# A change to a kernel

A Trainium2 kernel in raw Bass for eight cores. Each change is traced through the code before it is run; then its result is given, and at the end why.

## The inputs

From the reference program:

~~~python
kernel_name = 'mk_adaln_d2_jaxref_r8_97a993'
~~~

The reference program's inputs, by name, type and shape, before any split over the cores:

~~~text
L0_attn_seq: float32 [2, 1024, 128]
L0_attn_g_norm: float32 [128]
L0_attn_W_qkv: float32 [128, 3072]
L0_attn_W_out: float32 [1024, 128]
L0_attn_pm: float32 [2, 16, 16, 64]
L0_ffn_gate_w: float32 [64, 128]
L0_ffn_gate_bias: float32 [64]
L0_ffn_Wg: float32 [64, 88, 128]
L0_ffn_Wu: float32 [64, 88, 128]
L0_ffn_Wd: float32 [64, 128, 88]
L0_ffn_Sg: float32 [176, 128]
L0_ffn_Su: float32 [176, 128]
L0_ffn_Sd: float32 [128, 176]
L0_c: float32 [2, 128]
L0_wmod: float32 [128, 768]
L1_attn_norm_w: float32 [128]
L1_attn_op_w: float32 [128, 128]
L1_attn_op_b: float32 [128]
L1_attn_f_in_w: float32 [514, 64]
L1_attn_f_conv_w: float32 [384, 4]
L1_attn_f_conv_b: float32 [384]
L1_attn_f_dt_bias: float32 [2]
L1_attn_f_A_log: float32 [2]
L1_attn_f_D: float32 [2]
L1_attn_f_gnorm_w: float32 [128]
L1_attn_f_outp_w: float32 [64, 128]
L1_attn_b_in_w: float32 [514, 64]
L1_attn_b_conv_w: float32 [384, 4]
L1_attn_b_conv_b: float32 [384]
L1_attn_b_dt_bias: float32 [2]
L1_attn_b_A_log: float32 [2]
L1_attn_b_D: float32 [2]
L1_attn_b_gnorm_w: float32 [128]
L1_attn_b_outp_w: float32 [64, 128]
L1_ffn_w_router: float32 [128, 16]
L1_ffn_b_router: float32 [16]
L1_ffn_w1: float32 [512, 128]
L1_ffn_b1: float32 [512]
L1_ffn_w2: float32 [128, 512]
L1_ffn_b2: float32 [128]
L1_c: float32 [2, 128]
L1_wmod: float32 [128, 768]
~~~

## The kernel

This version passes the check below. Parts that the changes do not touch are left out, as marked.

~~~python
from contextlib import ExitStack
import numpy as np
import concourse.bass as bass
from concourse import mybir
F32 = mybir.dt.float32
F32R = mybir.dt.float32r
BF16 = mybir.dt.bfloat16
ALU = mybir.AluOpType
ACT = mybir.ActivationFunctionType
AX = mybir.AxisListType
P = 128
CORES, SPLIT_BATCH = 8, 2
BATCH, SEQ = 1, 1024
QUARTERS = CORES // SPLIT_BATCH
OWN = SEQ // QUARTERS
TOK = BATCH * SEQ
TILES = TOK // P
BLK = 256
# ... lines 19 to 23 left out
KEYS = SEG + PM
# ... lines 25 to 27 left out
QG = 4
UNITS = (ITER // P) * HEADS // QG
EXPERTS, FF, GROUPS, TOPG = 64, 88, 8, 4
GSIZE = EXPERTS // GROUPS
CHUNKS = EXPERTS * FF // P + 2
HD = 64
CONVPAD = 6
BLOCKS16, FBLK, FTOP = 16, 32, 4
# ... lines 36 to 40 left out
    def sb(name, shape, dt=F32):
        return ctx.enter_context(nc.sbuf_tensor(prefix + name, shape, dt))
# ... lines 43 to 47 left out
    def sem(name):
        return ctx.enter_context(nc.semaphore(prefix + name))
    return sb, ps, sem
def stage_start(nc, d, g):
    with ExitStack() as ctx:
        _, _, sem = alloc(nc, ctx)
        s_x, s_pad = sem("g_x"), sem("g_pad")
# ... lines 55 to 76 left out
        sb, ps, sem = alloc(nc, ctx)
# ... lines 78 to 237 left out
    a.maskb, a.identb = sb("maskb", [P, QG * KEYS], BF16), sb("identb", [P, P], BF16)
# ... lines 239 to 248 left out
def stage_attention(nc, d, g, a):
    with ExitStack() as ctx:
        sb, ps, sem = alloc(nc, ctx)
# ... lines 252 to 255 left out
        S = sb("S", [P, 2, 2, ITER])
# ... lines 257 to 261 left out
        PR = sb("PR", [P, 4, QG, KEYS])
        PT = sb("PT", [KEYS, 4, QG, P])
# ... lines 264 to 272 left out
        s_sc, s_mx, s_nm, s_exp, s_sum, s_rc, s_pr = (sem("a_" + n) for n in ("sc", "mx", "nm", "exp", "sum", "rc", "pr"))
        s_tr, s_ptev, s_av, s_oev, s_y, s_yev = (sem("a_" + n) for n in ("tr", "ptev", "av", "oev", "y", "yev"))
# ... lines 275 to 285 left out
        wo, pmk, maskb, identb, V = a.wo, a.pmk, a.maskb, a.identb, a.V
# ... lines 287 to 301 left out
        def _(pe):
            def scores(it, par, u):
# ... lines 304 to 307 left out
                bank = s_bank[:, u % 2, 0:QG * KEYS]
# ... lines 309 to 557 left out
RING, AHEAD, TBS = 4, 2, 2
# ... lines 559 to 564 left out
def stage_route(nc, d, g, r, e):
    with ExitStack() as ctx:
        sb, ps, sem = alloc(nc, ctx)
        gate, gbias = r.gate, r.gbias
        shape = [P, TILES, EXPERTS]
        HALF = TILES // 2
# ... lines 571 to 574 left out
        T8 = sb("T8", [P, TILES, 8])
        GM = sb("GM", [P, TILES, GROUPS])
        WS, WR = sb("WS", [P, TILES]), sb("WR", [P, TILES])
        RH = sb("RH", [P, TILES, EXPERTS], F32R)
        SP = sb("SP", [P, TILES, 2, EXPERTS])
        lg = ps.banks("lg", 2, HALF * EXPERTS).rearrange("p h (t e) -> p h t e", t=HALF)
        rt = ps("rt", [P, 2, 4, P])
        s_lg, s_sig, s_v, s_tr, s_ev, s_hl = (sem("r_" + n) for n in ("lg", "sig", "v", "tr", "ev", "hl"))
# ... lines 583 to 701 left out
def stage_experts(nc, d, g, e):
# ... lines 703 to 706 left out
    with ExitStack() as ctx:
        sb, ps, sem = alloc(nc, ctx)
        W, WH, WL = e.W, e.WH, e.WL
# ... lines 710 to 792 left out
        def _(act):
# ... lines 794 to 799 left out
            def high(U, j):
# ... lines 801 to 803 left out
                nc.scalar.activation(HHh[:, j, :], HH[:, j, :], ACT.Copy).then_inc(s_hi, 1)
            def take_sums(half):
                act.wait_ge(s_down, (half + 1) * CHUNKS * TBS)
                for tb in range(TBS):
                    nc.scalar.activation(g.Y[:, cols(half, tb)], acc[:, tb, :], ACT.Copy).then_inc(s_out, 1)
# ... lines 809 to 854 left out
        sb, _, _ = alloc(nc, ctx)
        g.RT = sb("RT", [P, TOK], F32R)
        g.Hh, g.Hl = sb("Hh", [P, TOK], F32R), sb("Hl", [P, TOK], F32R)
        _, ps, sem = alloc(nc, ctx)
# ... lines 859 to 869 left out
def mamba_loads(d, g, sb, sem):
# ... lines 871 to 880 left out
    for b in range(BATCH):
        t0, blocks = b * SEQ, (b + 1) * SEQ // BLK
# ... lines 883 to 889 left out
def stage_mamba_project(nc, g, m):
    with ExitStack() as ctx:
        sb, ps, sem = alloc(nc, ctx)
# ... lines 893 to 904 left out
        s_pad, s_wc, s_dt, s_v, s_act, s_job, s_ev, s_sum = (
            sem("p_" + n) for n in ("pad", "wc", "dt", "v", "act", "job", "ev", "sum"))
# ... lines 907 to 910 left out
        def blocks(eng, body):
# ... lines 912 to 954 left out
        def _(act):
            act.sem_inc(s_ev, 4)
            act.wait_ge(s_wc, 1)
            nc.scalar.activation(wch[:, :, :, :], wc[:, :, :, :], ACT.Copy).then_inc(s_wch, 1)
            act.wait_ge(s_pad, 5)
            for b in range(BATCH):
                act.wait_ge(m.s_u2[b], 64)
                for dr in range(DIRS):
                    nc.scalar.activation(U2h[:, dr, b, :], U2[:, dr, b, :], ACT.Copy).then_inc(s_u2h, 1)
# ... lines 964 to 1021 left out
def stage_mamba_scan(nc, g, m):
    SEQS, STEPS, SLOTS = DIRS * BATCH, SEQ // P, 4
    with ExitStack() as ctx:
        sb, ps, sem = alloc(nc, ctx)
# ... lines 1026 to 1038 left out
        (s_z, s_cp, s_ar, s_t, s_d, s_ed, s_bt, s_gm, s_dx, s_ds, s_mt, s_y, s_y1, s_y2, s_h1, s_h2, s_yt, s_yev) = (
            sem("s_" + n) for n in ("z", "cp", "ar", "t", "d", "ed", "bt", "gm", "dx", "ds", "mt", "y", "y1", "y2", "h1",
# ... lines 1041 to 1044 left out
        def tile(i, q):
            dr, b = q // BATCH, q % BATCH
            return i + b * STEPS if dr == 0 else i * -1 + (b * STEPS + STEPS - 1)
# ... lines 1048 to 1065 left out
        def _(act):
            nc.scalar.preload_act_table(ACT.Exp)
            def copy(i, q, U):
                if not early(U, SLOTS):
                    act.wait_ge(s_y, U - (SLOTS - 1))
                nc.scalar.activation(CP[:, U % SLOTS, :, :], m.XBC[:, q // BATCH, :, at(i, q)], ACT.Copy).then_inc(s_cp, 1)
            def body(i, q, U):
# ... lines 1073 to 1079 left out
                if not early(U, SLOTS):
                    act.wait_ge(s_mt, U - (SLOTS - 1))
                    act.wait_ge(s_y, U - (SLOTS - 1))
                nc.scalar.activation(ED[:, U % SLOTS, :, :], d_ps[:, q % 2, 0:2, :], ACT.Exp).then_inc(s_ed, 1)
                nc.scalar.activation(BT[:, U % SLOTS, :], d_ps[:, q % 2, 2, :], ACT.Copy).then_inc(s_bt, 1)
            def take_y(i, q, U):
                act.wait_ge(s_yt, U + 1)
                nc.scalar.activation(m.YB[:, q // BATCH, at(i, q)], yt_ps[:, q % 2, 0, :], ACT.Copy).then_inc(s_yev, 1)
# ... lines 1088 to 1093 left out
        def _(pool):
# ... lines 1095 to 1102 left out
            def body(i, q, U):
# ... lines 1104 to 1108 left out
                if not early(U):
                    pool.wait_ge(s_y, U - 1)
# ... lines 1111 to 1113 left out
        def _(pe):
# ... lines 1115 to 1128 left out
            def phase2(i, q, U):
                k = q % 2
                pe.wait_ge(s_mt, U + 1)
# ... lines 1132 to 1140 left out
                nc.tensor.matmul(y_ps[:, k, 2, :], BT[:, U % SLOTS, :], DS[:, k, :, :], start=True, stop=True).then_inc(s_y, 1)
# ... lines 1142 to 1161 left out
        def _(dve):
            nc.vector.memset(HST[:, :, :, :], 0.0).then_inc(s_z, 1)
            def body(i, q, U):
# ... lines 1165 to 1167 left out
                if not early(U):
                    dve.wait_ge(s_y, U - 1)
# ... lines 1170 to 1175 left out
                nc.vector.tensor_tensor(MT[:, k, :, :], ED[:, U % SLOTS, :, :], GM[:, k, :].unsqueeze(1).broadcast_to([P, 2, P]),
                                        ALU.mult).then_inc(s_mt, 1)
                if not early(U, 1):
                    result(*back(i, q, 1), U - 1)
            def result(i, q, U):
                k = q % 2
                dve.wait_ge(s_y, U + 1)
# ... lines 1183 to 1194 left out
def stage_mamba_output(nc, g, m):
    with ExitStack() as ctx:
        sb, ps, sem = alloc(nc, ctx)
# ... lines 1198 to 1253 left out
        def _(act):
# ... lines 1255 to 1263 left out
            def take_cat(n):
                blk = n // 2
                if n % 2:
# ... lines 1267 to 1269 left out
                    nc.scalar.activation(CAT[:, blk % 2, :], cat_ps[:, blk % 2, :], ACT.Copy).then_inc(s_cc, 1)
            steps((square, 0), (root, 1), (take_cat, 3))
        @block.gpsimd
        def _(pool):
# ... lines 1274 to 1277 left out
            def diagonal(n):
# ... lines 1279 to 1281 left out
                nc.gpsimd.tensor_tensor(DL[:, n % 2, :, :], g.ident[:, :].unsqueeze(1).broadcast_to([P, TB, P]),
                                        RL[:, n, :].unsqueeze(2).broadcast_to([P, TB, P]), ALU.mult).then_inc(s_dl, 1)
            steps((gate, 0), (diagonal, 2))
        @block.vector
        def _(dve):
# ... lines 1287 to 1290 left out
            def inverse(n):
# ... lines 1292 to 1299 left out
                nc.vector.tensor_tensor(DH[:, n % 2, :, :], g.ident[:, :].unsqueeze(1).broadcast_to([P, TB, P]),
                                        RH[:, n, :].unsqueeze(2).broadcast_to([P, TB, P]), ALU.mult).then_inc(s_r, 1)
# ... lines 1302 to 1316 left out
        sb, _, _ = alloc(nc, ctx)
# ... lines 1318 to 1327 left out
    f.wr, f.br = sb("wr", [P, BLOCKS16]), sb("br", [P, BLOCKS16])
    f.w1, f.b1, f.w2 = sb("w1", [P, HID1]), sb("b1", [P, HID1 // P]), sb("w2", [P, HID1 // P, P])
    f.w1h, f.w1l = (sb(n, [P, HID1], F32R) for n in ("w1h", "w1l"))
    f.sel, f.identb = sb("fsel", [BLOCKS16, HID1], BF16), sb("fidentb", [P, P], BF16)
    return f, [(f.wr[:, :], d["wr"]), (f.br[:, :], d["br"]), (f.w1[:, :], d["w1T"]), (f.b1[:, :], d["b1"]),
               (f.w2[:, :, :], d["w2T"]), (f.sel[:, :], d["self"]), (f.identb[:, :], d["identb"])]
def stage_ffn(nc, g, f, out):
    CH = HID1 // P
    with ExitStack() as ctx:
        sb, ps, sem = alloc(nc, ctx)
        wr, br, b1, w2, sel, identb = f.wr, f.br, f.b1, f.w2, f.sel, f.identb
        Hh, Hl = sb("fHh", [P, TOK], F32R), sb("fHl", [P, TOK], F32R)
        shape = [P, TILES, BLOCKS16]
        V, MX, SM, RC = sb("fV", shape), sb("fMX", [P, TILES]), sb("fSM", [P, TILES]), sb("fRC", [P, TILES])
        PA, PR = sb("PA", [P, TILES, BLOCKS16 + FTOP]), sb("fPR", [P, TILES, BLOCKS16 + FTOP])
        T8, MK = sb("fT8", [P, TILES, 8]), sb("MK", shape, BF16)
        MKT = sb("MKT", [BLOCKS16, TOK], BF16)
        HR = sb("HR", [P, CH, TOK])
        lg = ps("flg", [P, 512])
        mt_ps = ps("mt_ps", [BLOCKS16, 8, P], BF16)
        h_ps, y_ps = ps.banks("fh", 4, BLK), ps.banks("fy", 2, BLK)
        s_lg, s_v, s_exp, s_mt, s_mev, s_h, s_hr, s_mb, s_hm, s_y, s_yb, s_x, s_out = (
            sem("f_" + n) for n in ("lg", "v", "exp", "mt", "mev", "h", "hr", "mb", "hm", "y", "yb", "x", "out"))
# ... lines 1351 to 1355 left out
        def _(sp):
            sp.wait_ge(s_x, BLKS + QUARTERS)
# ... lines 1358 to 1360 left out
        def _(pe):
# ... lines 1362 to 1364 left out
            mm.then_inc(s_lg, 1)
            for J in range(JOBS):
                if J >= 4:
                    pe.wait_ge(s_hr, BLKS + J - 3)
                pe.wait_ge(s_v, J // CH + 1)
# ... lines 1370 to 1374 left out
            for half in range(BATCH):
                if half:
                    pe.wait_ge(s_mev, 1)
                for t in range(8):
                    mm = nc.tensor.transpose(mt_ps[:, t, :], MK[:, 8 * half + t, :], identb[:, :])
                mm.then_inc(s_mt, 1)
            for J in range(JOBS + 1):
                if J < JOBS:
                    pe.wait_ge(s_mev, J // (JOBS // BATCH) + 1)
                    if J == 0:
                        pe.wait_ge(s_hr, BLKS + JOBS)
                    if J >= 2:
                        pe.wait_ge(s_hm, J - 1)
                    nc.tensor.matmul(h_ps[:, 2 + J % 2, :], sel[:, (J % CH) * P:(J % CH + 1) * P], MKT[:, cols(J // CH)],
                                     start=True, stop=True).then_inc(s_mb, 1)
                if J >= 1:
                    K = J - 1
                    b, c = K // CH, K % CH
                    pe.wait_ge(s_hm, K + 1)
# ... lines 1394 to 1396 left out
                    if c == CH - 1:
                        mm.then_inc(s_y, 1)
        @block.scalar
        def _(act):
            nc.scalar.preload_act_table(ACT.Exp)
            for b in range(BLKS):
                nc.scalar.activation(Hh[:, cols(b)], g.H[:, cols(b)], ACT.Copy).then_inc(s_hr, 1)
            for J in range(JOBS):
                if J == 4:
                    act.wait_ge(s_v, BLKS + 3)
                    nc.scalar.activation(V[:, :, :], V[:, :, :], ACT.Exp).then_inc(s_exp, 1)
                act.wait_ge(s_h, J + 1)
                nc.scalar.activation(HR[:, J % CH, cols(J // CH)], h_ps[:, J % 4, :], ACT.Relu,
                                     bias=b1[:, J % CH:J % CH + 1]).then_inc(s_hr, 1)
            for half in range(BATCH):
                act.wait_ge(s_mt, half + 1)
                nc.scalar.activation(MKT[:, half * SEQ:(half + 1) * SEQ].rearrange("e (t k) -> e t k", t=8),
                                     mt_ps[:, :, :], ACT.Copy).then_inc(s_mev, 1)
            for b in range(BLKS):
                act.wait_ge(s_y, b + 1)
                nc.scalar.activation(g.Y[:, cols(b)], y_ps[:, b % 2, :], ACT.Identity, bias=g.vec["b2"]).then_inc(s_yb, 1)
        @block.vector
        def _(dve):
# ... lines 1420 to 1426 left out
            for b in range(BLKS):
                dve.wait_ge(s_hr, b + 1)
                step(nc.vector.tensor_tensor(Hl[:, cols(b)], g.H[:, cols(b)], Hh[:, cols(b)], ALU.subtract), wait=False)
            over = lambda t: t[:, :].unsqueeze(2).broadcast_to(shape)
            dve.wait_ge(s_lg, 1)
# ... lines 1432 to 1438 left out
            dve.wait_ge(s_exp, 1)
# ... lines 1440 to 1442 left out
            for t in range(TILES):
                step(nc.vector.max(T8[:, t, :], PA[:, t, :]), wait=(t == TILES - 1))
            for t in range(TILES):
                step(nc.vector.match_replace(PR[:, t, :], T8[:, t, :], PA[:, t, :], -1.0), wait=(t == TILES - 1))
            step(nc.vector.tensor_scalar(MK[:, :, :], PR[:, :, 0:BLOCKS16], -1.0, None, ALU.is_equal))
            assert n == FFN_STEPS, n
            for J in range(JOBS):
                at = HR[:, J % CH, cols(J // CH)]
                dve.wait_ge(s_mb, J + 1)
                dve.wait_ge(s_hr, BLKS + J + 1)
                nc.vector.tensor_tensor(at, at, h_ps[:, 2 + J % 2, :], ALU.mult).then_inc(s_hm, 1)
            for b in range(BLKS):
                batch = b * BLK // SEQ
                dve.wait_ge(s_yb, b + 1)
                nc.vector.scalar_tensor_tensor(out=g.X[:, cols(b)], in0=g.Y[:, cols(b)],
                                               scalar=g.mod[:, 1, 5, batch:batch + 1], in1=g.X[:, cols(b)],
                                               op0=ALU.mult, op1=ALU.add).then_inc(s_x, 1)
            for q in range(QUARTERS):
                dve.wait_ge(s_x, BLKS + q)
                quarter = g.X[:, q * OWN:(q + 1) * OWN]
                if q == 0:
                    nc.vector.tensor_scalar(g.H[:, 0:OWN], quarter, g.mine[:, 0:1], None, ALU.mult).then_inc(s_x, 1)
                else:
                    nc.vector.scalar_tensor_tensor(out=g.H[:, 0:OWN], in0=quarter, scalar=g.mine[:, q:q + 1],
                                                   in1=g.H[:, 0:OWN], op0=ALU.mult, op1=ALU.add).then_inc(s_x, 1)
# ... lines 1468 to 1471 left out
        sb, _, _ = alloc(nc, ctx)
# ... lines 1473 to 1496 left out
WIN = OWN + 2 * HALO
WT = 88
WTILES = WIN // WT
# ... lines 1500 to 1511 left out
def window_start(d, g, nc, w, a):
    n = SPAN
    sb, sem = a.sb, a.sem
# ... lines 1515 to 1520 left out
    s_x, s_c, s_id, s_vec, s_silu, s_first, s_dve, s_one = (
# ... lines 1522 to 1524 left out
    def sync_program(sp):
        sp.dma_start(a.X0[:, :], d["x_span"]).then_inc(s_x, 16)
        sp.dma_start(g.center[:, :], d["center"]).then_inc(s_x, 16)
# ... lines 1528 to 1534 left out
        sp.dma_start(a.identb[:, :], d["identb"]).then_inc(a.s_mask, 16)
# ... lines 1536 to 1564 left out
    def tensor_program(pe):
# ... lines 1566 to 1579 left out
        pe.wait_ge(s_x, 32)
        nc.tensor.matmul(d_ps, g.center[:, :], a.X0[:, :], start=True, stop=True).then_inc(s_d, 1)
# ... lines 1582 to 1624 left out
    a.sb, a.sem = sb, sem
# ... lines 1626 to 1629 left out
    a.mask, a.identb = sb("amask", [P, 2 * KEYS + HALO_KEYS + PM], BF16), sb("identb", [P, P], BF16)
# ... lines 1631 to 1641 left out
def window_attention(nc, g, w, a, e, prefetch):
    STEPS, QUARTER, HALO_STEP, RING = 9, 4, 7, 3
# ... lines 1644 to 1651 left out
    HK = HALO_KEYS + PM
    with ExitStack() as ctx:
        sb, _, sem = alloc(nc, ctx, "own_")
        TURNS = 4
        T, S = sb("T", [P, TURNS, SPAN]), sb("S", [P, TURNS, SPAN])
# ... lines 1657 to 1660 left out
        PR, PT = sb("PR", [P, RING, QG * KEYS]), sb("PT", [HK, RING, QG, P])
# ... lines 1662 to 1665 left out
        s_sc, s_mn, s_exp, s_sum, s_rc, s_pr = (sem("a_" + n) for n in ("sc", "mn", "exp", "sum", "rc", "pr"))
        s_tr, s_ptev, s_av, s_oev, s_y = (sem("a_" + n) for n in ("tr", "ptev", "av", "oev", "y"))
# ... lines 1668 to 1705 left out
        def _(pe):
# ... lines 1707 to 1721 left out
            def scores(s):
# ... lines 1723 to 1733 left out
                if s >= 1:
                    pe.wait_ge(s_exp, s - 1 if s - 1 == HALO_STEP else s)
# ... lines 1736 to 1837 left out
            project_out(3, STEPS).then_inc(s_y, 1)
        @block.vector
        def _(dve):
# ... lines 1841 to 1857 left out
            def normalise(s):
                k, keys = heads(s), HK if s == HALO_STEP else KEYS
                dve.wait_ge(s_exp, s + 1)
# ... lines 1861 to 1864 left out
                nc.vector.tensor_tensor(probabilities(s), probabilities(s),
                                        RC[:, s % 2, 0:k].unsqueeze(2).broadcast_to([P, k, keys]), ALU.mult).then_inc(s_pr, 1)
# ... lines 1867 to 1894 left out
            dve.wait_ge(s_y, 1)
# ... lines 1896 to 1930 left out
        def _(act):
            def take_v(k):
                v, c = V_PARTS[k]
                act.wait_ge(s_v, k + 1)
                if c == 2:
                    nc.scalar.activation(Vh[0:HALO_KEYS, BANK * v:BANK * (v + 1)], v_bank[0:HALO_KEYS, :], ACT.Copy).then_inc(s_vev, 1)
                    return
                for half in range(2):
                    nc.scalar.activation(V[0:SEG, 2 * c + half, BANK * v:BANK * (v + 1)], v_bank[SEG * half:SEG * (half + 1), :],
                                         ACT.Copy).then_inc(s_vev, 1)
            def take_pt(s):
# ... lines 1942 to 1945 left out
                nc.scalar.activation(PT[0:keys, s % RING, 0:heads(s), :],
                                     pt_bank[0:keys, s % 2, 0:P * heads(s)].rearrange("k (j p) -> k j p", p=P), ACT.Copy).then_inc(s_ptev, 1)
            def take_o(s):
                act.wait_ge(s_av, s + 1)
                if s == HALO_STEP:
                    ends = OT[:, :, :].rearrange("p c (i e) -> p c i e", e=HALO)[:, :, 0:WIN // HALO:WIN // HALO - 1, :]
                    nc.scalar.activation(ends, o_bank[:, 0:2 * HALO * PAIRS].rearrange("p (c i e) -> p c i e", i=2, e=HALO),
                                         ACT.Copy).then_inc(s_oev, 1)
                    return
                q, t = unit(s)
                nc.scalar.activation(OT[:, 2 * q:2 * q + 2, HALO + P * t:HALO + P * (t + 1)], o_bank[:, 0:2 * P].rearrange("p (c k) -> p c k", c=2),
                                     ACT.Copy).then_inc(s_oev, 1)
# ... lines 1958 to 1960 left out
            nc.scalar.activation(Kh[:, :, HALO_KEYS:HK], a.pmk[:, :, :], ACT.Copy, scale=-(DH ** -0.5)).then_inc(s_pm, 1)
            for k in range(V_AHEAD):
                take_v(k)
            def exponents(s):
# ... lines 1965 to 1973 left out
                ins.then_inc(s_exp, 1)
            def round_weights(first, count):
                for c in range(first, first + count):
                    act.wait_ge(e.s_w[e.load_of[c]], 16)
                    nc.scalar.activation(e.WH[:, c, :, :], e.W[:, c, 0:2, :], ACT.Copy).then_inc(e.s_wh, 1)
# ... lines 1979 to 1996 left out
            nc.scalar.activation(g.mod[:, :, :, :], mod_ps, ACT.Copy).then_inc(s_gate, 1)
# ... lines 1998 to 2021 left out
def window_moe_buffers(nc, d, sb, sem):
# ... lines 2023 to 2025 left out
    e.sel = sb("esel", [EXPERTS, SPREADS * P])
# ... lines 2027 to 2029 left out
    small = [(e.gate[:, :], d["gateT"], e.s_small), (e.gbias[:, :], d["gbias"], e.s_small), (e.sel[:, :], d["spread"], e.s_small)]
# ... lines 2031 to 2040 left out
def window_experts(nc, d, g, w, e, m, f):
    n, RING, T = WIN, DEPTH + 4, WT
    shape = [T, WTILES, EXPERTS]
    with ExitStack() as ctx:
        sb, ps, sem = alloc(nc, ctx, "own_")
        D, XN, SQ = (sb("w1" + k, [P, n]) for k in ("D", "XN", "SQ"))
# ... lines 2047 to 2054 left out
        T8, WS, WR = sb("T8", [T, WTILES, 8]), sb("WS", [T, WTILES]), sb("WR", [T, WTILES])
# ... lines 2056 to 2060 left out
        lg = lr_ps[0:T, 0:WTILES * EXPERTS].rearrange("p (t e) -> p t e", t=WTILES)
# ... lines 2062 to 2066 left out
        s_d, s_sq, s_ms, s_root, s_inv, s_r, s_ap = (sem("w1" + k) for k in ("d", "sq", "ms", "root", "inv", "r", "ap"))
        s_hf, s_high, s_low = sem("r_hf"), sem("r_high"), sem("r_low")
        s_lg, s_sig, s_v, s_route, s_tr, s_rt, s_sp, s_rb = (sem("r_" + k) for k in ("lg", "sig", "v", "route", "tr", "rt", "sp", "rb"))
# ... lines 2070 to 2083 left out
        def _(act):
# ... lines 2085 to 2091 left out
            act.wait_ge(s_lg, 1)
            nc.scalar.activation(SC[:, :, :], lg, ACT.Sigmoid).then_inc(s_sig, 1)
            nc.scalar.preload_act_table(ACT.Silu)
            def round_weights(c):
# ... lines 2096 to 2098 left out
                nc.scalar.activation(e.WH[:, c % SPLIT_SLOTS, :, :], loaded(c, slice(0, 2)), ACT.Copy).then_inc(e.s_wh, 1)
            for c in range(CHUNKS):
# ... lines 2101 to 2104 left out
                if c < LEAD:
                    act.wait_ge(s_u, c + 1)
                    nc.scalar.activation(TP[:, c, :], u_ps[:, c % 3, :], ACT.Copy).then_inc(s_uc, 1)
                if c == LEAD:
                    act.wait_ge(s_tr, 1)
                    nc.scalar.activation(RT[:, :], rt, ACT.Copy).then_inc(s_rt, 1)
                if c in spread_steps:
                    q = spread_steps.index(c)
                    act.wait_ge(s_sp, q + 1)
                    nc.scalar.activation(RB[:, q, :], spread, ACT.Copy).then_inc(s_rb, 1)
# ... lines 2115 to 2210 left out
        def _(pe):
# ... lines 2212 to 2224 left out
            def spread_routes(q):
# ... lines 2226 to 2228 left out
                nc.tensor.matmul(spread, e.sel[:, q * P:(q + 1) * P], RT[:, :], start=True, stop=True).then_inc(s_sp, 1)
            def down(c):
# ... lines 2231 to 2234 left out
                nc.tensor.matmul(acc[:, 0:n], loaded(c, 2), TP[:, c % RING, :], start=c == 0, stop=c == CHUNKS - 1,
                                 skip_group_check=True).then_inc(s_down, 1)
            fill(nc, g, acc[:, :], FILL[0])
            nc.tensor.matmul(d_ps, g.center[:, :], w.X[:, :], start=True, stop=True).then_inc(s_d, 1)
# ... lines 2239 to 2252 left out
            for t in range(WTILES):
                mm = nc.tensor.matmul(lg[:, t, :], w.H[:, t * T:(t + 1) * T], e.gate[:, :], start=True, stop=True)
            mm.then_inc(s_lg, 1)
# ... lines 2256 to 2266 left out
OTILES = OWN // P
# ... lines 2268 to 2277 left out
             (m.cb[:, :, :], d["cb"]), (m.dtb[:, :], d["dtb"]), (m.al[:, :], d["alog"]), (m.skip[:, :], d["skip"]),
             (m.wp[:, :], d["wps"]), (m.op[:, :], d["opT"]), (m.exists[:, :], d["exists"])]
    m.loads = len(pairs)
    return m, [(dst, src, m.s_load) for dst, src in pairs]
def window_ffn_buffers(d, sb, sem):
# ... lines 2283 to 2295 stand in the diff
        W, T, WS, n, TS, CH = WIN, WT, WTILES, OWN, OTILES, HID1 // P
        shape = [P, TS, 4]
        D, XN, SQ = (sb("w2" + k, [P, W]) for k in ("D", "XN", "SQ"))
        ST, R, IDM = sb("w2ST", [T, 2, WS]), sb("w2R", [T, 2, WS]), sb("IDM", [T, WS, T])
        ZTG, ZO, ZC = (sb(k, [P, DIRS, P]) for k in ("ZTG", "ZO", "ZC"))
# ... lines 2301 to 2306 left out
        per = [P, DIRS, TS, 2]
        S, S2, WT2 = sb("S_tok", per), sb("S2_tok", per), sb("WT2", per)
        MS, OST, OR = (sb(k, [P, DIRS, TS]) for k in ("oMS", "oST", "oR"))
        XH, XF = sb("XH", [P, n]), sb("XF", [P, n])
        D3, XN3, SQ3 = (sb("w3" + k, [P, n]) for k in ("D", "XN", "SQ"))
        ST3, R3 = sb("w3ST", [P, TS]), sb("w3R", [P, TS])
        w1a, wra, b1s, brs, gb2 = sb("w1a", [P, HID1]), sb("wra", [P, BLOCKS16]), sb("b1s", [P, CH]), sb("brs", [P, BLOCKS16]), sb("gb2", [P, 1])
# ... lines 2314 to 2321 stand in the diff
        ms_ps = (small[0:T, 0:WS], small[0:T, WS:2 * WS])
        zt_ps = (bank[3][:, 0:P], bank[4][:, 0:P])
        zz_ps = bank[5][:, :].rearrange("p (d k f) -> p d k f", d=DIRS, k=2)
        dt_ps = small[:, 8:8 + 4 * TS].rearrange("p (t k) -> p t k", k=4)
        bc_ps = bank[3][:, 16:16 + DIRS * TS].rearrange("p (d t) -> p d t", d=DIRS)
        y2_ps = small[:, 24:24 + 2 * DIRS * TS].rearrange("p (d t h) -> p d t h", d=DIRS, h=2)
        bad_ps, b1_ps, br_ps = small[0:1, 40:41], bank[3][:, 44:44 + CH], bank[3][:, 48:48 + BLOCKS16]
        ms3_ps = small[:, 64:64 + TS]
        w_ps, d3_ps, o_ps = (spare[:, 0:n], bank[4][:, 0:n]), bank[2][:, 0:n], bank[3][:, 0:n]
# ... lines 2331 to 2337 stand in the diff
        s_dt, s_v, s_act, s_job, s_ev, s_half, s_xh, s_bcp, s_bc, s_xz, s_y2q, s_y2, s_more = (
            sem("p_" + k) for k in ("dt", "v", "act", "job", "ev", "half", "xh", "bcp", "bc", "xz", "y2q", "y2", "more"))
# ... lines 2340 to 2347 stand in the diff
        shift3, scale3, gate3 = (g.mod[:, 1, k, 0:1] for k in range(3, 6))
        def flag(engine):
            return nc.values_load(g.general[0:1, 0:1], engines=[engine.engine], min_val=0, max_val=1)
        def job(J, dr):
            return bank[2 * (J % 3) + dr][:, 0:n]
# ... lines 2353 to 2356 left out
        def tile(t):
            return slice(t * P, (t + 1) * P)
        def sync_program(sp):
            sp.wait_ge(s_general, 1)
            g.is_general["sync"] = flag(nc.sync)
            sp.wait_ge(s_x, 1)
            sp.dma_start(out, w.XO[:, :]).then_inc(g.s_out, 16)
        def gpsimd_program(pool):
# ... lines 2365 to 2369 left out
            nc.gpsimd.tensor_tensor(wra[:, :], f.wr[:, :], scale3.broadcast_to([P, BLOCKS16]), ALU.mult).then_inc(s_wa, 1)
            nc.gpsimd.tensor_tensor(w1a[:, :], f.w1[:, :], scale3.broadcast_to([P, HID1]), ALU.mult).then_inc(s_wa, 1)
            pool.wait_ge(s_general, 1)
            g.is_general["gpsimd"] = flag(nc.gpsimd)
        def tensor_program(pe):
            def pad(k):
                fill(nc, g, spare[:, :], TAIL_FILL[k])
# ... lines 2377 to 2389 left out
            pad(0)
            nc.tensor.matmul(d_ps, g.center[:, :], w.X[:, :], start=True, stop=True).then_inc(s_d, 1)
# ... lines 2392 to 2394 left out
            pad(1)
            mean_squares(0)
            pad(2)
            over_features(0)
            pe.wait_ge(s_ztg, DIRS)
            for dr in range(DIRS):
                for k, right in enumerate((g.ident, g.center)):
                    mm = nc.tensor.matmul(zz_ps[:, dr, k, :], ZTG[:, dr, :], right[:, :], start=True, stop=True)
            mm.then_inc(s_zz, 1)
            pad(3)
            mean_squares(1)
            pad(4)
            over_features(1)
            pad(5)
            pe.wait_ge(s_u, 1)
            for t in range(TS):
                mm = nc.tensor.matmul(dt_ps[:, t, :], w.U[:, HALO + t * P:HALO + (t + 1) * P], m.wdt[:, :], start=True, stop=True)
            mm.then_inc(s_dt, 1)
            for J, c in enumerate(JOBS):
# ... lines 2414 to 2419 left out
                        mm = nc.tensor.matmul(job(J, dr), m.wz[rows(dr), :], w.U[rows(dr), OWN_AT], start=True, stop=True)
                else:
                    for k in range(TAPS):
                        for dr in range(DIRS):
                            at = first_tap(dr, k)
# ... lines 2425 to 2449 stand in the diff
                    for h in range(2):
                        mm = nc.tensor.matmul(w_ps[dr][rows(h), tile(t)], WT2[:, dr, t, h:h + 1].broadcast_to([P, HD]), g.ident[:, :],
                                              start=True, stop=True)
                mm.then_inc(s_wb, 1)
            for dr in range(DIRS):
                pe.wait_ge(s_yn, dr + 1)
                mm = nc.tensor.matmul(d3_ps, ZC[:, dr, :], YN[:, dr, :], start=False, stop=(dr == DIRS - 1), skip_group_check=True)
            mm.then_inc(s_d3, 1)
            for dr in range(DIRS):
                mm = nc.tensor.matmul(o_ps, ZO[:, dr, :], YN[:, dr, :], start=(dr == 0), stop=(dr == DIRS - 1))
            mm.then_inc(s_o, 1)
            pe.wait_ge(s_sq3, 1)
# ... lines 2462 to 2475 stand in the diff
                mm = nc.tensor.matmul(lg_ps[:, t, :], XN3[:, tile(t)], wra[:, :], start=True, stop=True)
# ... lines 2477 to 2491 stand in the diff
                pe.wait_ge(s_hm, c + 1)
                mm = nc.tensor.matmul(y_ps, f.w2[:, c, :], HR[:, c, :], start=(c == 0), stop=(c == CH - 1))
            mm.then_inc(s_y, 1)
        def scalar_program(act):
            act.wait_ge(s_d, 1)
# ... lines 2497 to 2527 left out
            nc.scalar.activation(SQ3[:, :], d3_ps, ACT.Square).then_inc(s_sq3, 1)
            act.wait_ge(s_ms3, 1)
            nc.scalar.activation(ST3[:, :], ms3_ps, ACT.Sqrt, bias=g.eps5).then_inc(s_st3, 1)
            nc.scalar.preload_act_table(ACT.Exp)
            act.wait_ge(s_l, 1)
            nc.scalar.activation(V[:, :, :], V[:, :, :], ACT.Exp).then_inc(s_exp, 1)
# ... lines 2534 to 2541 stand in the diff
            done = 0
            def step(ins):
                nonlocal done
                ins.then_inc(s_v, 1)
                done += 1
                dve.wait_ge(s_v, done)
            nc.vector.tensor_tensor(IDM[:, :, :], g.ident[0:T, 0:T].unsqueeze(1).broadcast_to([T, WS, T]),
                                    m.exists[:, :].unsqueeze(2).broadcast_to([T, WS, T]), ALU.mult).then_inc(s_idm, 1)
# ... lines 2550 to 2569 left out
            step(nc.vector.tensor_tensor(VV[:, :, :], dt_ps, m.dtb[:, :].unsqueeze(1).broadcast_to(shape), ALU.add))
# ... lines 2571 to 2575 left out
            step(nc.vector.tensor_scalar(IZ[:, :, :], DD[:, :, :], 0.0, None, ALU.is_equal))
# ... lines 2577 to 2584 left out
            step(nc.vector.tensor_scalar(XH[:, :], w.H[:, OWN_AT], g.vec["op_b"], gate, ALU.add, ALU.mult))
            nc.vector.tensor_tensor(XH[:, :], XH[:, :], w.X[:, OWN_AT], ALU.add).then_inc(s_xh, 1)
            dve.wait_ge(s_xh, 1)
            nc.vector.tensor_scalar(XF[:, :], XH[:, :], gb2[:, :], None, ALU.add).then_inc(s_xh, 1)
# ... lines 2589 to 2595 left out
            step(nc.vector.tensor_tensor(S[:, :, :, :], DT[:, :, :].rearrange("p t (d h) -> p d t h", d=DIRS),
                                         bc_ps.unsqueeze(3).broadcast_to(per), ALU.mult))
            step(nc.vector.tensor_tensor(S[:, :, :, :], S[:, :, :, :],
                                         m.skip[:, :].rearrange("p (d h) -> p d h", d=DIRS).unsqueeze(2).broadcast_to(per), ALU.add))
            step(nc.vector.tensor_tensor(S2[:, :, :, :], S[:, :, :, :], S[:, :, :, :], ALU.mult))
            dve.wait_ge(s_y2, 1)
# ... lines 2602 to 2616 stand in the diff
                                                in1=A[:, :].unsqueeze(1).broadcast_to(shape), op0=ALU.mult, op1=ALU.mult))
            step(nc.vector.tensor_scalar(KEPT[:, :, :], AA[:, :, :], CARRY_GONE, None, ALU.is_le))
            step(nc.vector.tensor_reduce(BAD[:, :], KEPT[:, :, :].rearrange("p t k -> p (t k)"), AX.X, ALU.min))
            nc.vector.tensor_scalar(BAD[:, :], BAD[:, :], -1.0, 1.0, ALU.mult, ALU.add).then_inc(s_flag, 1)
            dve.wait_ge(s_sq3, 1)
            nc.vector.tensor_copy(D3[:, :], d3_ps)
# ... lines 2623 to 2627 left out
            dve.wait_ge(s_xh, 2)
            nc.vector.tensor_tensor(w.XO[:, :], XF[:, :], o_ps, ALU.add).then_inc(s_x3, 1)
            dve.wait_ge(s_bad, 1)
            step(nc.vector.tensor_scalar(F[:, 0:1], bad_ps, 1.0, None, ALU.min))
            nc.vector.tensor_copy(g.general[:, :], F[:, 0:1]).then_inc(s_general, 1)
            dve.wait_ge(s_more, 2)
            marked = FTOP
            def mark(ins):
                nonlocal marked
                ins.then_inc(s_fv, 1)
                marked += 1
                dve.wait_ge(s_fv, marked)
            over = lambda t: t[:, :].unsqueeze(2).broadcast_to(routes)
            dve.wait_ge(s_lg, 1)
            mark(nc.vector.tensor_tensor(V[:, :, :], lg_ps, brs[:, :].unsqueeze(1).broadcast_to(routes), ALU.add))
            mark(nc.vector.tensor_reduce(MX[:, :], V[:, :, :], AX.X, ALU.max))
            nc.vector.tensor_tensor(V[:, :, :], V[:, :, :], over(MX), ALU.subtract).then_inc(s_l, 1)
            dve.wait_ge(s_exp, 1)
            mark(nc.vector.tensor_reduce(SM[:, :], V[:, :, :], AX.X, ALU.add))
            mark(nc.vector.reciprocal(RC[:, :], SM[:, :]))
            mark(nc.vector.tensor_tensor(PA[:, :, 0:BLOCKS16], V[:, :, :], over(RC), ALU.mult))
            for t in range(TS):
# ... lines 2650 to 2656 stand in the diff
                nc.vector.tensor_tensor(HR[:, c, :], HR[:, c, :], mask_ps, ALU.mult).then_inc(s_hm, 1)
            dve.wait_ge(s_x3, 1)
            dve.wait_ge(s_y, 1)
            nc.vector.scalar_tensor_tensor(out=w.XO[:, :], in0=y_ps, scalar=gate3, in1=w.XO[:, :], op0=ALU.mult, op1=ALU.add).then_inc(s_x, 1)
            dve.wait_ge(s_general, 1)
# ... lines 2662 to 2669 left out
        sb, _, sem = alloc(nc, top, "own_")
# ... lines 2671 to 2688 left out
def program(nc, d, out):
    with ExitStack() as ctx:
        sb, _, sem = alloc(nc, ctx)
        g = Shared()
        g.mod, g.vecs = sb("mod", [P, 2, 6, BATCH]), sb("vecs", [P, len(VECS)])
        g.ident, g.center, g.ones = (sb(n, [P, P]) for n in ("ident", "center", "ones"))
# ... lines 2695 to 2703 left out
        for name, engine in (("tensor", nc.tensor), ("scalar", nc.scalar), ("vector", nc.vector), ("gpsimd", nc.gpsimd), ("sync", nc.sync)):
            engine.br_cond(g.is_general[name] < 1, on_true="no_general_path", on_false="general_path")
        with nc.body("general_path"):
# ... lines 2707 to 2711 left out
            nc.br("no_general_path")
        nc.switch_bb("no_general_path")
        nc.sync.wait_ge(g.s_out, 16)
def constants():
    def bits(a):
        return np.ascontiguousarray((np.ascontiguousarray(a, np.float32).view(np.uint32) >> 16).astype(np.uint16))
    inv = (1.0 / np.float32(10000.0) ** (np.arange(0, DH, 2, dtype=np.float32) / np.float32(DH))).astype(np.float32)
    ang = np.repeat(np.arange(SEQ, dtype=np.float32)[:, None] * inv, 2, axis=-1)
    sign = np.where(np.arange(DH) % 2 == 0, np.float32(-1), np.float32(1))
# ... lines 2721 to 2728 left out
    pm, before, behind = j >= SEG + HALO, (j >= 2 * HALO) | (j <= ends), (j >= HALO) & (j <= HALO + ends)
    halo = np.concatenate([pm | before, pm | behind])
    maskw = np.concatenate([-mask, -mask, np.where(halo, 0.0, BIG)], 1)
    tri = np.stack([r <= c, r > c, r >= c, r < c], axis=1)
    sel = np.zeros((CHUNKS, P, P), np.float32)
    for ch in range(CHUNKS - 2):
        e = (ch * P + np.arange(P)) // FF
        sel[ch, e, np.arange(P)] = sel[ch, EXPERTS + e, np.arange(P)] = 1
    self_ = np.repeat(np.eye(BLOCKS16, dtype=np.float32), FBLK, axis=1)
    eye = np.eye(P, dtype=np.float32)
# ... lines 2739 to 2745 stand in the diff
    L["wmod"] = np.stack([a["L0_wmod"], a["L1_wmod"]], 1)
    L["vecs"] = np.stack([a["L0_attn_g_norm"], a["L1_attn_norm_w"], a["L1_attn_op_b"], a["L1_ffn_b2"],
                          a["L1_attn_f_gnorm_w"], a["L1_attn_b_gnorm_w"],
                          np.repeat(a["L1_attn_f_D"], HD), np.repeat(a["L1_attn_b_D"], HD)], 1)
    w = a["L0_attn_W_qkv"]
# ... lines 2751 to 2759 left out
    def hidden(e, s, spread=False):
        if spread:
            e = e.reshape(SPREADS, EXPERTS // SPREADS, PER_SPREAD, -1, P).transpose(0, 2, 1, 3, 4)
        s = np.concatenate([s.reshape(2, FF, P), np.zeros((2, P - FF, P), s.dtype)], 1)
# ... lines 2764 to 2769 left out
    L["w4"] = np.stack([wg.transpose(0, 2, 1), wu.transpose(0, 2, 1), wd, sel], 2).reshape(CHUNKS, P, 4 * P)
# ... lines 2771 to 2773 left out
    L["wz"] = np.stack([np.concatenate([m[:, 0:P], np.zeros((HD, P), m.dtype)]) for m in inw], 1)
    L["wxs"] = np.concatenate([m[:, P:4 * P] for m in inw])
    L["wzw"] = np.concatenate([m[:, 0:P] for m in inw])
    wdt = np.zeros((P, 4), np.float32)
# ... lines 2778 to 2780 left out
    L["cw"] = np.stack([np.stack([np.repeat(m[[3 - 2 * q, 2 - 2 * q]], HD, axis=0) for q in range(2)], 1) for m in cw], 1)
    L["cws"] = np.concatenate([np.repeat(m[None], HD, axis=0) for m in cw])
# ... lines 2783 to 2789 left out
    L["wr"] = a["L1_ffn_w_router"]
    L["br"] = np.broadcast_to(a["L1_ffn_b_router"], (P, BLOCKS16))
    order = np.arange(HID1).reshape(BLOCKS16, HID1 // P, P // BLOCKS16).transpose(1, 0, 2).reshape(-1)
# ... lines 2793 to 2827 left out
~~~

## The check

Each version is built for the chip and then run in the instruction-level simulator with its race detector on. The run must end, and the outputs must be finite and agree with the reference within bounds. A version can fail by a data race, a semaphore race, a deadlock, NaN or inf, wrong values, a read of memory that it has not written, or a refusal by the build. The simulator fills memory that was never written with NaN and refuses most reads of bytes that still belong to an earlier tile. The race detector takes semaphore waits and drains, with what follows from them, as order. Queue order serves between TensorE's matmuls and transposes, except in the row-tile case below; on another engine it does not order a compute instruction's write after an earlier compute instruction's read, whatever the distance. It also counts as data races, when nothing orders them, two engines on one PSUM bank and 32-partition quadrant, reads included; two matmuls from different row tiles of one tiling mode into one bank and quadrant; and two Pool instructions in which different Q7 cores both read or both write the same 16 partitions, the cores being counted from each operand's start partition. A wait on an engine's compute instruction covers its earlier compute instructions. Most reads of SBUF or PSUM bytes last written under another tensor's name are refused, padding included.

## Change 1, to the kernel above

~~~diff
--- before.py
+++ after.py
@@ -2283,13 +2283,13 @@
     f = Shared()
     f.wr, f.br = sb("wr", [P, BLOCKS16]), sb("br", [P, BLOCKS16])
     f.w1, f.b1, f.w2 = sb("w1", [P, HID1]), sb("b1", [P, HID1 // P]), sb("w2", [P, HID1 // P, P])
-    f.sel, f.identb = sb("fsel", [BLOCKS16, P], BF16), sb("fidentb", [P, P], BF16)
+    f.identb = sb("fidentb", [P, P], BF16)
     f.s_load = sem("f_load")
     pairs = [(f.wr[:, :], d["wr"]), (f.br[:, :], d["br"]), (f.w1[:, :], d["w1s"]), (f.b1[:, :], d["b1s"]),
-             (f.w2[:, :, :], d["w2s"]), (f.sel[:, :], d["blocks"]), (f.identb[:, :], d["identb"])]
+             (f.w2[:, :, :], d["w2s"]), (f.identb[:, :], d["identb"])]
     f.loads = len(pairs)
     return f, [(dst, src, f.s_load) for dst, src in pairs]
-TAIL_FILL = (1, 1, 2, 1, 2, 4, 3, 4, 2, 2, 1, 6)
+TAIL_FILL = (1, 1, 2, 1, 2, 4, 2, 2, 6)
 def window_tail(nc, g, w, m, f, out):
     with ExitStack() as ctx:
         sb, ps, sem = alloc(nc, ctx, "own_")
@@ -2314,8 +2314,8 @@
         routes = [P, TS, BLOCKS16]
         V, MX, SM, RC = sb("fV", routes), sb("fMX", [P, TS]), sb("fSM", [P, TS]), sb("fRC", [P, TS])
         PA, PR = (sb(k, [P, TS, BLOCKS16 + FTOP]) for k in ("PA", "fPR"))
-        T8, MK = sb("fT8", [P, TS, 8]), sb("MK", routes, BF16)
-        MKT, HR = sb("MKT", [BLOCKS16, TS, P], BF16), sb("HR", [P, CH, n])
+        T8, MK = sb("fT8", [P, TS, 8]), sb("MK", [P, TS, P], BF16)
+        HR = sb("HR", [P, CH, n])
         bank = [ps(f"tail{k}", [P, BANK]) for k in range(6)]
         small, spare = ps("tail_small", [P, BANK]), ps("tail_spare", [P, BANK])
         d_ps, r_ps = bank[0][:, 0:W], (bank[1][:, 0:W], bank[2][:, 0:W])
@@ -2331,7 +2331,6 @@
         r3_ps = bank[0][:, 0:n]
         lg_ps = bank[1][:, 0:TS * BLOCKS16].rearrange("p (t e) -> p t e", t=TS)
         y_ps, mask_ps = bank[1][:, 0:n], bank[3][:, 0:n]
-        mt_ps = small[0:BLOCKS16, 128:128 + TS * P // 2].bitcast(BF16).rearrange("e (t k) -> e t k", t=TS)
         h_ps = (bank[4][:, 0:n], bank[5][:, 0:n], bank[2][:, 0:n], bank[0][:, 0:n])
         s_d, s_sq, s_ms, s_root, s_inv, s_r, s_ap, s_h, s_u, s_idm, s_zt, s_ztg, s_zz, s_zev = (
             sem("w2" + k) for k in ("d", "sq", "ms", "root", "inv", "r", "ap", "h", "u", "idm", "zt", "ztg", "zz", "zev"))
@@ -2340,8 +2339,8 @@
         s_oms, s_ost, s_wt, s_wb, s_yn, s_flag, s_bad = (sem("p_" + k) for k in ("oms", "ost", "wt", "wb", "yn", "flag", "bad"))
         s_d3, s_o, s_sq3, s_ms3, s_st3, s_r3, s_sp3, s_xn3, s_x3, s_wa = (
             sem("w3" + k) for k in ("d", "o", "sq", "ms", "st", "r", "sp", "xn", "x3", "wa"))
-        s_lg, s_fv, s_l, s_exp, s_mk, s_mt, s_mev, s_hp, s_hr, s_mb, s_hm, s_y, s_x = (
-            sem("f_" + k) for k in ("lg", "v", "l", "exp", "mk", "mt", "mev", "h", "hr", "mb", "hm", "y", "x"))
+        s_lg, s_fv, s_l, s_exp, s_mk, s_hp, s_hr, s_mb, s_hm, s_y, s_x = (
+            sem("f_" + k) for k in ("lg", "v", "l", "exp", "mk", "h", "hr", "mb", "hm", "y", "x"))
         s_general = sem("general")
         JOBS = (1, 2, 0, 3)
         shift, scale, gate = (g.mod[:, 1, k, 0:1] for k in range(3))
@@ -2425,25 +2424,23 @@
                             mm = nc.tensor.matmul(job(J, dr), m.wc[rows(dr), k, c * P:(c + 1) * P], w.U[rows(dr), at:at + n],
                                                   start=(k == 0), stop=(k == TAPS - 1), skip_group_check=True)
                 mm.then_inc(s_job, 1)
-            pe.wait_ge(s_xh, 1)
             pe.wait_ge(s_ev, 2 * DIRS)
-            nc.tensor.matmul(d3_ps, g.center[:, :], XH[:, :], start=True, stop=False, skip_group_check=True)
-            for c in range(CH):
-                nc.tensor.matmul(b1_ps[:, c:c + 1], f.w1[:, c * P:(c + 1) * P], shift3, start=True, stop=True)
-            nc.tensor.matmul(br_ps, shift3.broadcast_to([P, P]), f.wr[:, :], start=True, stop=True).then_inc(s_more, 1)
             for dr in range(DIRS):
                 pe.wait_ge(s_bcp, dr + 1)
                 for t in range(TS):
                     mm = nc.tensor.matmul(bc_ps[:, dr, t:t + 1], BC[:, dr, tile(t)], g.ones[:, 0:1], start=True, stop=True)
             mm.then_inc(s_bc, 1)
-            pad(6)
+            pe.wait_ge(s_xh, 1)
+            nc.tensor.matmul(d3_ps, g.center[:, :], XH[:, :], start=True, stop=False, skip_group_check=True)
             pe.wait_ge(s_half, 3)
             for dr in range(DIRS):
                 pe.wait_ge(s_y2q, dr + 1)
                 for t in range(TS):
                     mm = nc.tensor.matmul(y2_ps[:, dr, t, :], XZ2[:, dr, tile(t)], half[:, :], start=True, stop=True)
             mm.then_inc(s_y2, 1)
-            pad(7)
+            for c in range(CH):
+                nc.tensor.matmul(b1_ps[:, c:c + 1], f.w1[:, c * P:(c + 1) * P], shift3, start=True, stop=True)
+            nc.tensor.matmul(br_ps, shift3.broadcast_to([P, P]), f.wr[:, :], start=True, stop=True).then_inc(s_more, 1)
             pe.wait_ge(s_wt, 1)
             for dr in range(DIRS):
                 for t in range(TS):
@@ -2462,14 +2459,14 @@
             for t in range(TS):
                 mm = nc.tensor.matmul(ms3_ps[:, t:t + 1], SQ3[:, tile(t)], g.mean_col[:, :], start=True, stop=True)
             mm.then_inc(s_ms3, 1)
-            pad(8)
+            pad(6)
             pe.wait_ge(s_r3, 1)
             for t in range(TS):
                 mm = nc.tensor.matmul(r3_ps[:, tile(t)], R3[:, t:t + 1].broadcast_to([P, P]), g.ident[:, :], start=True, stop=True)
             mm.then_inc(s_sp3, 1)
             pe.wait_ge(s_flag, 1)
             nc.tensor.matmul(bad_ps, BAD[:, :], g.ones[:, 0:1], start=True, stop=True).then_inc(s_bad, 1)
-            pad(9)
+            pad(7)
             pe.wait_ge(s_wa, 2)
             pe.wait_ge(s_xn3, 1)
             for t in range(TS):
@@ -2477,15 +2474,13 @@
             mm.then_inc(s_lg, 1)
             for c in range(CH):
                 nc.tensor.matmul(h_ps[c], w1a[:, c * P:(c + 1) * P], XN3[:, :], start=True, stop=True).then_inc(s_hp, 1)
-            pad(11)
+            pad(8)
             pe.wait_ge(s_mk, 1)
+            pe.wait_ge(s_x3, 1)
             for t in range(TS):
-                mm = nc.tensor.transpose(mt_ps[:, t, :], MK[:, t, :], f.identb[:, :])
-            mm.then_inc(s_mt, 1)
-            pad(10)
-            pe.wait_ge(s_mev, 1)
-            pe.wait_ge(s_x3, 1)
-            nc.tensor.matmul(mask_ps, f.sel[:, :], MKT[:, :, :].rearrange("e t k -> e (t k)"), start=True, stop=True).then_inc(s_mb, 1)
+                mm = nc.tensor.matmul(mask_ps[:, tile(t)], MK[:, t, :], f.identb[:, :],
+                                      start=True, stop=True)
+            mm.then_inc(s_mb, 1)
             pe.wait_ge(s_general, 1)
             g.is_general["tensor"] = flag(nc.tensor)
             for c in range(CH):
@@ -2534,8 +2529,6 @@
             for c in range(CH):
                 act.wait_ge(s_hp, c + 1)
                 nc.scalar.activation(HR[:, c, :], h_ps[c], ACT.Relu, bias=b1s[:, c:c + 1]).then_inc(s_hr, 1)
-            act.wait_ge(s_mt, 1)
-            nc.scalar.activation(MKT[:, :, :], mt_ps[:, :, :], ACT.Copy).then_inc(s_mev, 1)
             act.wait_ge(s_general, 1)
             g.is_general["scalar"] = flag(nc.scalar)
         def vector_program(dve):
@@ -2602,15 +2595,15 @@
             nc.vector.tensor_tensor(S2[:, :, :, :], S2[:, :, :, :], y2_ps, ALU.mult).then_inc(s_oms, 1)
             dve.wait_ge(s_oms, 1)
             nc.vector.tensor_tensor(MS[:, :, :], S2[:, :, :, 0], S2[:, :, :, 1], ALU.add).then_inc(s_oms, 1)
-            dve.wait_ge(s_more, 1)
-            nc.vector.tensor_tensor(b1s[:, :], f.b1[:, :], b1_ps, ALU.add)
-            nc.vector.tensor_tensor(brs[:, :], f.br[:, :], br_ps, ALU.add).then_inc(s_more, 1)
             dve.wait_ge(s_ost, 1)
             step(nc.vector.reciprocal(OR[:, :, :], OST[:, :, :]))
             nc.vector.tensor_tensor(WT2[:, :, :, :], S[:, :, :, :], OR[:, :, :].unsqueeze(3).broadcast_to(per), ALU.mult).then_inc(s_wt, 1)
             for dr in range(DIRS):
                 dve.wait_ge(s_wb, dr + 1)
                 nc.vector.tensor_tensor(YN[:, dr, :], XZ[:, dr, :], w_ps[dr], ALU.mult).then_inc(s_yn, 1)
+            dve.wait_ge(s_more, 1)
+            nc.vector.tensor_tensor(b1s[:, :], f.b1[:, :], b1_ps, ALU.add)
+            nc.vector.tensor_tensor(brs[:, :], f.br[:, :], br_ps, ALU.add).then_inc(s_more, 1)
             for k in range(FTOP):
                 nc.vector.memset(PA[:, :, BLOCKS16 + k:BLOCKS16 + k + 1], 2.0 + k).then_inc(s_fv, 1)
             step(nc.vector.scalar_tensor_tensor(out=AA[:, :, :], in0=DT[:, :, :], scalar=-1.0,
@@ -2650,7 +2643,8 @@
                 mark(nc.vector.max(T8[:, t, :], PA[:, t, :]))
             for t in range(TS):
                 mark(nc.vector.match_replace(PR[:, t, :], T8[:, t, :], PA[:, t, :], -1.0))
-            nc.vector.tensor_scalar(MK[:, :, :], PR[:, :, 0:BLOCKS16], -1.0, None, ALU.is_equal).then_inc(s_mk, 1)
+            nc.vector.tensor_scalar(MK[:, :, :].rearrange("p t (e r) -> p t e r", e=BLOCKS16),
+                                    PR[:, :, 0:BLOCKS16].unsqueeze(3).broadcast_to([P, TS, BLOCKS16, P // BLOCKS16]), -1.0, None, ALU.is_equal).then_inc(s_mk, 1)
             dve.wait_ge(s_mb, 1)
             for c in range(CH):
                 dve.wait_ge(s_hr, c + 1)
@@ -2739,7 +2733,7 @@
     f = lambda a: np.ascontiguousarray(a, np.float32)
     return {"cs": f(cs), "rope": f(rope), "spread": f(np.repeat(np.eye(EXPERTS), P * SPREADS // EXPERTS, axis=1)), "maskw": bits(maskw), "maskb": bits(np.tile(mask, (1, QG))), "identb": bits(eye), "ident": eye,
             "center": f(eye - np.float32(1 / P)), "tri": f(tri), "sel": f(sel),
-            "self": bits(self_), "blocks": bits(np.repeat(np.eye(BLOCKS16, dtype=np.float32), P // BLOCKS16, axis=1))}
+            "self": bits(self_)}
 def layouts(x, sel):
     a = {k: np.asarray(v) for k, v in x.items()}
     L = {}
~~~

### Trace

1. The diff, hunk by hunk.
 - Buffers: `f.sel` and its load are dropped. `TAIL_FILL` has nine entries.
 - Tiles: `MK` becomes [P, TS, P] BF16 and `MKT` goes.
 - PSUM and semaphores: `mt_ps` (in `small`), `s_mt` and `s_mev` go.
 - PE middle: the `bc_ps` matmuls (bank 3) come first, then `d3_ps` (bank 2), then `y2_ps` (`small`), then `b1_ps` and `br_ps` (bank 3) with `s_more`. Two pads are dropped.
 - PE late: pads are renumbered. Transpose plus select becomes TS matmuls from `MK` and `f.identb` into `mask_ps` (bank 3).
 - ACT: the `MKT` copy is dropped.
 - DVE middle: the `b1s`/`brs` adds move from before `s_ost` to after the two `YN` products.
 - DVE late: `MK` is written as a four-dimensional pattern with a broadcast input.
 - Host: `"blocks"` is dropped.

2. Sizes. OWN = 1024/4 = 256, so n = 256 and TS = OTILES = 2. `br_ps` has 16 columns and is `bank[3][:, 48:64]`. `b1_ps` is `bank[3][:, 44:44 + CH]`; HID1 is BLOCKS16 × FBLK = 512 columns wide in `self_`, so CH = 4 and it covers 44:48. `bc_ps` is bank 3 columns 16:20. `o_ps` and `mask_ps` are bank 3 columns 0:256.

3. Removed names. `f.sel` was read only by the removed select matmul among the printed lines. `mt_ps` was read only by the removed ACT copy. `s_mt` and `s_mev` lose increment and wait together on PE and ACT. `f.loads = len(pairs)` follows the shorter list. Pads now run 0 to 8 and the tuple (1, 1, 2, 1, 2, 4, 2, 2, 6) has indices 0 to 8, so no index runs out.

4. Is the new mask product right? The DVE pattern writes `MK[p, t, 8e + r]` = (PR[p, t, e] == -1), with P // BLOCKS16 = 8. The input has a stride-0 last dim, the output is bf16 in SBUF, and three free dims remain. The matmul gives MK[:, t, :].T @ I, hence mask[feature, token]. Feature row 8e + r carries block e, exactly what `np.repeat(np.eye(16), 8, axis=1)` selected. Both operands are bf16, the output is fp32 and 128 columns wide, and every value is 0 or 1. `start=True` at t = 1 clears the bank's bits but not the data of t = 0, and nothing accumulates there. The values hold.

5. May PE write `mask_ps` in bank 3? `pe.wait_ge(s_x3, 1)` follows the DVE read of `o_ps`, whose `XO` add increments `s_x3`. `MK` is ready by `s_mk`. The DVE reads the mask after `s_mb`. This site is ordered.

6. Does `d3_ps` after the `bc_ps` matmuls hurt? Bank 2 was last a job bank: J = 1, dr = 0 gives 2·1 + 0. `pe.wait_ge(s_ev, 2 * DIRS)` still stands before it. `XH` is covered by `s_xh` ≥ 1. TensorE order serves between matmuls outside the row-tile case. Nothing is wrong here.

7. The moved `b1_ps`/`br_ps` matmuls now follow the `bc_ps` matmuls. Which DVE reads share bank 3 at that time? After `mm.then_inc(s_bc, 1)` the DVE runs `step(nc.vector.tensor_tensor(S..., bc_ps..., ALU.mult))`. PE meanwhile passes `s_half`, `s_y2q` 1 and 2, issues y2, then writes bank 3 at 44:64. No printed wait lets PE know that the `bc_ps` read ended: the next one, `pe.wait_ge(s_wt, 1)`, comes after the writes. The lines that increment `s_y2q` are left out. If they belong to the DVE part before the S step, or to another engine that does not wait on that step, the two accesses collide on one bank in all four quadrants. That is likely, but it rests partly on unseen lines.

8. Now the reader side. DVE order after the change:
 - `WT2` with `s_wt` = 1;
 - wait `s_wb` 1, `YN[:, 0]`, `s_yn` = 1;
 - wait `s_wb` 2, `YN[:, 1]`, `s_yn` = 2;
 - `dve.wait_ge(s_more, 1)`, already met since PE issued those matmuls before w_ps;
 - `b1s = f.b1 + b1_ps`, then `brs = f.br + br_ps`, with `s_more` = 2.

 PE order: the w_ps matmuls with `s_wb`; dr = 0: wait `s_yn` ≥ 1, d3 matmul; dr = 1: wait `s_yn` ≥ 2, d3 matmul, `s_d3`. Then `nc.tensor.matmul(o_ps, ZO[:, dr, :], YN[:, dr, :], start=(dr == 0), ...)` writes bank 3 columns 0:256.

9. Does anything order the `b1_ps`/`br_ps` reads before the `o_ps` write? The last PE wait before it is `s_yn` ≥ 2, and that increment belongs to `YN[:, 1]`, which precedes the two reads on the DVE queue. A wait on a compute instruction covers its engine's earlier compute instructions, not later ones. No `pe.wait_ge(s_more, 2)` is printed there, and the PE section from `s_yn` through the `o_ps` matmuls is printed in full. `s_more` = 2 comes from the second read itself, and only the DVE's later `dve.wait_ge(s_more, 2)` is printed for it. The suspicion stays open at every line.

10. Did the old place order them? There the adds stood before `WT2`, whose `s_wt` increment PE awaits before w_ps and hence before o_ps. That edge covered both reads. The move removes it. The overlap is also byte for byte: columns 44:64 lie inside 0:256 on all 128 partitions. After a single d3 matmul, PE can overwrite router and hidden biases that the DVE is reading. The PSUM page of the Trainium skill also calls a TensorE write beside a VectorE read of one bank and quadrant a collision.

11. Remaining places. Pad 6 writes `spare`, whose `w_ps[0]` read ended by `s_yn` ≥ 1. The late pads have no printed reader. Semaphore counts for `s_more` remain 1 from PE and 2 from DVE, so no wait starves. Dropping `MKT` and `fsel` against a wider `MK` is a small space change.

12. Weighing. Nothing points to a build refusal or deadlock, and the mask rewrite is numerically sound. Two bank 3 hazards come from the moved bias work: `bc_ps` read against the `b1_ps` write (partly unseen), and the `b1_ps`/`br_ps` reads against the `o_ps` write (fully printed, unordered on every schedule). The forecast is a reported data race in bank 3, ahead of any comparison of values.

Verdict before the run: it fails with a data race (chance of passing: 4 in 100).

### Result

The version failed with a data race.

~~~text
PsumBankConflict: PSUM bank conflict (core 0): PE WRITE(own_tail3) and the earlier DVE READ(own_tail3) both use PSUM bank 3, partitions 0-31, and nothing orders them: the earlier instruction is DVE instruction #254 and engine PE is only synchronized with DVE instructions through #253.
Prior Instruction I-2549 : DVE TensorTensor wait:S[own_p_bc]>=1 out=[dt.float32@own_S_tok_set:[[8, 128], [1, 8]]] in=[dt.float32@own_DT_set:[[8, 128], [2, 2], [4, 2], [1, 2]], dt.float32@own_tail3_set+16:[[512, 128], [1, 4], [0, 2]]] op=AluOpType.mult  update:S[own_p_v]++1
Current Instruction I-2357 :  PE Matmult out=[dt.float32@own_tail3_set+44:[[512, 128], [1, 1]]] in=[dt.float32@mod_set+9:[[12, 128], [1, 1]], dt.float32@own_w1_set:[[512, 128], [1, 128]]] start_tensor_calc=True stop_tensor_calc=True tile_size=(128, 128) tile_position=(0, 0) 
~~~

## Trying a fix

Step 7 found this fault: I-2357 writes `b1_ps` (`own_tail3` +44) while DVE #254, I-2549, may still read `bc_ps` (+16); PE knows only #253. PE needs `s_oms` ≥ 1, incremented behind that read. Step 9's open bias reads before `o_ps` need `s_more` ≥ 2.

~~~diff
--- before.py
+++ after.py
@@ -2439,4 +2439,5 @@
                     mm = nc.tensor.matmul(y2_ps[:, dr, t, :], XZ2[:, dr, tile(t)], half[:, :], start=True, stop=True)
             mm.then_inc(s_y2, 1)
+            pe.wait_ge(s_oms, 1)
             for c in range(CH):
                 nc.tensor.matmul(b1_ps[:, c:c + 1], f.w1[:, c * P:(c + 1) * P], shift3, start=True, stop=True)
@@ -2453,4 +2454,5 @@
                 mm = nc.tensor.matmul(d3_ps, ZC[:, dr, :], YN[:, dr, :], start=False, stop=(dr == DIRS - 1), skip_group_check=True)
             mm.then_inc(s_d3, 1)
+            pe.wait_ge(s_more, 2)
             for dr in range(DIRS):
                 mm = nc.tensor.matmul(o_ps, ZO[:, dr, :], YN[:, dr, :], start=(dr == 0), stop=(dr == DIRS - 1))
~~~

The `S2` product that raises `s_oms` follows the `bc_ps` read and needs only `s_y2`, issued before the new wait. The second `s_oms` increment is ordered after the first. `s_more` reaches 2 from PE and the DVE adds, which need only earlier PE work, so no cycle arises. No buffer grows. The remaining risk is a later fault in the mask rewrite or in left-out lines, which the early stop hid; it looks small. Chance of passing: 88 in 100.

The patched version passed the check.

The run confirms that the two waits together clear the reported fault; it was not run on a chip, and neither wait was tested alone. The patch cures by order. It gives up overlap: the bias matmuls now also wait for the `S2` product. "needs only `s_y2`" is false: `s_bc` comes before it too. "need only earlier PE work" is false: the DVE also waits for `s_ost` before the adds, and no printed PE line raises it. Issuing the bias matmuls after `pe.wait_ge(s_wt, 1)` would also order them behind the `bc_ps` read, in place of the `s_oms` wait; the `s_more` wait would still be needed. That variant was not run.

## Why change 1 failed

The deciding rule is in the check's text and the PSUM page of the Trainium skill: two engines on one bank and 32-partition quadrant need an order, even at different columns.

Before the change the bias matmuls preceded `bc_ps` on PE, and the `s_bc` wait put the read after them. The bias reads stood before `WT2`, whose `s_wt` increment PE awaits.

A chip would be exposed too: the PSUM page measures this collision as error status 1004 with mostly wrong reads whenever the accesses overlap in time. Whether they overlap here is not run.

The trace in hindsight. Step 7 decided it: it names the exact reported pair. It rested on left-out `s_y2q` lines, and the message settles that doubt. Steps 8 to 10 found a second fault, the bias reads against the `o_ps` write. The printed code supports it, but no run names it; the patched version orders it by `pe.wait_ge(s_more, 2)`. Step 12 called that one "fully printed" and the reported one "partly unseen"; the reported pair comes first in PE order.

To carry over. When matmuls or the VectorE reads of their results are moved later, list every other tile in their PSUM bank, and check that each TensorE write and each VectorE access that share a 32-partition quadrant of that bank are ordered, whatever the columns. The order may come from a direct wait on the increment of the earlier access or of a later compute instruction of the same engine, or from a chain of waits through another engine.
